# Window-maximum tiles of the attention stage: tile order, the layout of the masked-score buffer, and the size of the maxima buffer with its transpose

A Trainium2 kernel in raw Bass, reviewed for correctness before it was run.

## The reference

~~~python
import numpy as np
import jax
import jax.numpy as jnp
def _softmax(x, axis=-1):
    return jax.nn.softmax(x, axis=axis)
def _gelu(x):
    return jax.nn.gelu(x, approximate=True)
def _silu(x):
    return jax.nn.silu(x)
def _sigmoid(x):
    return jax.nn.sigmoid(x)
def _layernorm(x, axis=-1, eps=1e-05):
    m = jnp.mean(x, axis=axis, keepdims=True)
    v = jnp.var(x, axis=axis, keepdims=True)
    return (x - m) / jnp.sqrt(v + eps)
def _scatter_add(tgt, idx, src, axis=0):
    return tgt.at[idx].add(src)
def _segment_sum(src, seg, n):
    return jax.ops.segment_sum(src, seg, n)
kernel_name = 'mk_seq_preln_d1_jaxref_r4_96f8ed'
def setup_inputs(seed: int=0):
    np.random.seed(seed)
    _w = jnp.asarray
    def _L0_attn_setup():
        import jax, jax.numpy as jnp
        import numpy as np
        B, T, D = (2, 512, 256)
        H = 16
        HD = D // H
        WINDOW = 128
        N_GLOBAL = 1
        SCALE = 1.0 / np.sqrt(HD)
        def _attend_mask(T):
            idx = jnp.arange(T)
            dist = jnp.abs(idx[:, None] - idx[None, :])
            attend = dist <= WINDOW
            glb = idx < N_GLOBAL
            attend = attend | glb[:, None] | glb[None, :]
            return attend
        key = jax.random.key(seed)
        ks = jax.random.split(key, 5)
        scale_w = 1.0 / np.sqrt(D)
        return {'x': jax.random.normal(ks[0], (B, T, D), dtype=jnp.float32), 'Wq': jax.random.normal(ks[1], (D, D), dtype=jnp.float32) * scale_w, 'Wk': jax.random.normal(ks[2], (D, D), dtype=jnp.float32) * scale_w, 'Wv': jax.random.normal(ks[3], (D, D), dtype=jnp.float32) * scale_w, 'Wo': jax.random.normal(ks[4], (D, D), dtype=jnp.float32) * scale_w}
    _L0_attn_in = _L0_attn_setup()
    def _L0_ffn_setup():
        import jax, jax.numpy as jnp
        import numpy as np
        def _bitlinear(x, w_latent):
            scale = jax.lax.stop_gradient(jnp.clip(jnp.mean(jnp.abs(w_latent), axis=1, keepdims=True), 1e-05, None))
            tern = jnp.clip(jnp.round(w_latent / scale), -1.0, 1.0)
            w = w_latent + jax.lax.stop_gradient(tern - w_latent)
            return x @ (w * scale).T
        key = jax.random.key(seed)
        ks = jax.random.split(key, 6)
        dim, hidden, rank = (256, 1024, 16)
        B, S = (4, 1024)
        x = jax.random.normal(ks[0], (B, S, dim), dtype=jnp.float32)
        w_fc = 0.02 * jax.random.normal(ks[1], (hidden, dim), dtype=jnp.float32)
        w_proj = 0.02 * jax.random.normal(ks[2], (dim, hidden), dtype=jnp.float32)
        u = 0.02 * jax.random.normal(ks[3], (hidden, rank), dtype=jnp.float32)
        v = 0.02 * jax.random.normal(ks[4], (rank, dim), dtype=jnp.float32)
        fast_b = jax.random.normal(ks[5], (rank, rank), dtype=jnp.float32)
        gate = jnp.float32(0.05)
        return {'x': x, 'fast_b': fast_b, 'w_fc': w_fc, 'w_proj': w_proj, 'u': u, 'v': v, 'gate': gate}
    _L0_ffn_in = _L0_ffn_setup()
    _d = {'L0_attn_x': _L0_attn_in['x'], 'L0_attn_Wq': _L0_attn_in['Wq'], 'L0_attn_Wk': _L0_attn_in['Wk'], 'L0_attn_Wv': _L0_attn_in['Wv'], 'L0_attn_Wo': _L0_attn_in['Wo'], 'L0_ffn_fast_b': _L0_ffn_in['fast_b'], 'L0_ffn_w_fc': _L0_ffn_in['w_fc'], 'L0_ffn_w_proj': _L0_ffn_in['w_proj'], 'L0_ffn_u': _L0_ffn_in['u'], 'L0_ffn_v': _L0_ffn_in['v'], 'L0_ffn_gate': _L0_ffn_in['gate']}
    _x0 = _d['L0_attn_x']
    _d['L0_attn_x'] = jax.random.normal(jax.random.fold_in(jax.random.key(seed), 1), (4, 2048, 256), dtype=_x0.dtype)
    del _x0
    return _d
def reference(L0_attn_x, L0_attn_Wq, L0_attn_Wk, L0_attn_Wv, L0_attn_Wo, L0_ffn_fast_b, L0_ffn_w_fc, L0_ffn_w_proj, L0_ffn_u, L0_ffn_v, L0_ffn_gate):
    def _L0_attn_ref(x, Wq, Wk, Wv, Wo):
        import jax, jax.numpy as jnp
        import numpy as np
        B, T, D = (2, 512, 256)
        H = 16
        HD = D // H
        WINDOW = 128
        N_GLOBAL = 1
        SCALE = 1.0 / np.sqrt(HD)
        def _attend_mask(T):
            idx = jnp.arange(T)
            dist = jnp.abs(idx[:, None] - idx[None, :])
            attend = dist <= WINDOW
            glb = idx < N_GLOBAL
            attend = attend | glb[:, None] | glb[None, :]
            return attend
        Bb, Tt, Dd = x.shape
        q = (x @ Wq.T).reshape(Bb, Tt, H, HD).transpose(0, 2, 1, 3)
        k = (x @ Wk.T).reshape(Bb, Tt, H, HD).transpose(0, 2, 1, 3)
        v = (x @ Wv.T).reshape(Bb, Tt, H, HD).transpose(0, 2, 1, 3)
        attend = _attend_mask(Tt)
        logits = jnp.einsum('bhqd,bhkd->bhqk', q, k) * SCALE
        logits = jnp.where(attend[None, None, :, :], logits, -jnp.inf)
        weights = jax.nn.softmax(logits, axis=-1)
        weights = jnp.nan_to_num(weights)
        out = jnp.einsum('bhqk,bhkd->bhqd', weights, v)
        out = out.transpose(0, 2, 1, 3).reshape(Bb, Tt, Dd)
        return out @ Wo.T
    def _L0_ffn_ref(x, fast_b, w_fc, w_proj, u, v, gate):
        import jax, jax.numpy as jnp
        import numpy as np
        def _bitlinear(x, w_latent):
            scale = jax.lax.stop_gradient(jnp.clip(jnp.mean(jnp.abs(w_latent), axis=1, keepdims=True), 1e-05, None))
            tern = jnp.clip(jnp.round(w_latent / scale), -1.0, 1.0)
            w = w_latent + jax.lax.stop_gradient(tern - w_latent)
            return x @ (w * scale).T
        h = _bitlinear(x, w_fc) + gate * (x @ v.T @ fast_b.T @ u.T)
        r = jnp.maximum(h, 0.0)
        return _bitlinear(r * r, w_proj)
    x = L0_attn_x
    x = x + _L0_attn_ref(_layernorm(x, axis=-1), L0_attn_Wq, L0_attn_Wk, L0_attn_Wv, L0_attn_Wo)
    x = x + _L0_ffn_ref(_layernorm(x, axis=-1), L0_ffn_fast_b, L0_ffn_w_fc, L0_ffn_w_proj, L0_ffn_u, L0_ffn_v, L0_ffn_gate)
    return x
_drawn_inputs = setup_inputs
def setup_inputs(seed=0):
    import zlib
    import numpy as np
    out = dict(_drawn_inputs(seed))
    spreads = {}
    factors = {'L0_ffn_fast_b': 8.0, 'L0_ffn_u': 8.0, 'L0_ffn_v': 8.0}
    for name, (base, spread) in spreads.items():
        noise = np.random.default_rng([zlib.crc32(name.encode()), seed]).standard_normal(out[name].shape)
        drawn = base * np.exp(spread * noise) if base else spread * noise
        out[name] = jnp.asarray(drawn.astype(out[name].dtype))
    for name, factor in factors.items():
        out[name] = (out[name] * factor).astype(out[name].dtype)
    return out
~~~

## The kernel before

This version failed with a data race:

~~~text
RaceCondition: Single-core race (core 0)
WRITE(a_masked) without proper synchronization with prior op WRITE(a_masked) which is DVE instruction #421, but this WRITE is only synchronized with DVE instructions through #420.
Prior Instruction I-9486 : DVE TENSOR_TENSOR_REDUCE_ADD_MAX out=[dt.float32@a_masked_set:[[2338, 128], [1, 258]], dt.float32@a_max_set:[[512, 128], [1, 1]]] in=[dt.float32@a_turn0_set+130:[[512, 128], [1, 258]], dt.bfloat16@a_band_set+130:[[388, 128], [1, 258]], -300000000000000000000000000000000000000, 1] isa_opcode=174 verify=True op_name=TENSOR_TENSOR_REDUCE_ADD_MAX rd1_en=True subdim=0 shape=CustomDveShape.TTSS imm2=0.0 row=1 perf_max=0 stateful=False 
Current Instruction I-9489 : DVE TENSOR_TENSOR_REDUCE_ADD_MAX out=[dt.float32@a_masked_set+130:[[2338, 128], [1, 258]], dt.float32@a_max_set+8:[[512, 128], [1, 1]]] in=[dt.float32@a_turn1_set+130:[[512, 128], [1, 258]], dt.bfloat16@a_band_set+130:[[388, 128], [1, 258]], -300000000000000000000000000000000000000, 1] isa_opcode=174 verify=True op_name=TENSOR_TENSOR_REDUCE_ADD_MAX rd1_en=True subdim=0 shape=CustomDveShape.TTSS imm2=0.0 row=1 perf_max=0 stateful=False 
~~~

Parts that the change does not touch are left out, as marked.

~~~python
from contextlib import ExitStack
import numpy as np
import concourse.bass as bass
from concourse import mybir
ACT = mybir.ActivationFunctionType
ALU = mybir.AluOpType
AX = mybir.AxisListType
F32 = mybir.dt.float32
F32R = mybir.dt.float32r
BF16 = mybir.dt.bfloat16
P = 128
B, T, D = 4, 2048, 256
H, HD = 16, 16
HID = 1024
RANK = 16
MH = HID // P
N = B * T
KT = D // P
GT = 512
TB = GT // P
G = N // GT
GB = T // GT
VW = HD + 1
VROW = H * VW
EPS = 1e-5
QSCALE = 1.0 / float(np.sqrt(HD))
NEG = -3.0e38
ROUND = 4
DMA = 16
HIGH, LOW = 0, 1
PLACE = ({HIGH: 0, LOW: 1}, {LOW: 0, HIGH: 1})
PARTS = 2
SLOT_ROWS = 3 * HD
SHIFT_ROWS = 2
HEAD_ROWS = 64
PAIRS = 2
NQ = 4
UPG = H // NQ
UNITS = G * UPG
UPB = GB * UPG
P0_BUFS = 2 * UPG
KEY0 = 2
KPITCH = P + KEY0
KGT = TB * KPITCH
KROW = T // P * KPITCH
WINDOW = 3 * KPITCH - KEY0
# ... lines 47 to 85 left out
class Norm:
    def __init__(self, nc, ctx, name):
        def sb(n, shape):
            return ctx.enter_context(nc.sbuf_tensor(f"{name}_{n}", shape, F32))
# ... lines 90 to 97 left out
        self.s_step = ctx.enter_context(nc.semaphore(f"{name}_step"))
        self.s_sd = ctx.enter_context(nc.semaphore(f"{name}_sd"))
        self.s_back = ctx.enter_context(nc.semaphore(f"{name}_back"))
# ... lines 101 to 152 left out
def stage_project(nc, x, weights, q_dram, k_dram, va_dram, o_dram):
    NB, QR, VS = T // P, 32, VROW + VW
    with ExitStack() as ctx:
        def sb(name, shape, dt=F32):
            return ctx.enter_context(nc.sbuf_tensor(f"p_{name}", shape, dt))
        def sem(name):
            return ctx.enter_context(nc.semaphore(f"p_{name}"))
# ... lines 160 to 190 left out
        banks = [ctx.enter_context(nc.psum_tensor(f"p_bank{i}", [P, GT], F32)) for i in range(8)]
# ... lines 192 to 207 left out
        STORES = 2 * 2 * KT + 1
        MASKS = 3 * KT + 3 + 1 + B
# ... lines 210 to 212 left out
        LN, LT, LP = 1, 2, 3
        def part_of(q, u, part):
# ... lines 215 to 217 left out
            return k_parts[:, q.par, u - KT, place, :].rearrange("p (n e) -> p n e", e=KPITCH)[:, :, 0:P]
        def blocks(bank):
            return bank[:].rearrange("p (n e) -> p n e", e=P)
        block = ctx.enter_context(nc.Block())
# ... lines 222 to 285 left out
        def _(pe):
# ... lines 287 to 315 left out
            def body(at):
                def turn():
                    if q := at(LT):
                        pe.wait_ge(norm.s_back, norm.done(q))
# ... lines 320 to 345 left out
            pe.wait_ge(s_rv, 1)
            pe.transpose(turn_bank[0:B * H, 0:P], m_tok[:], ident[:]).then_inc(s_rpe, 1)
            pe.wait_ge(s_rv, 3)
            pe.matmul(over_bank[:, 0:B * H], ones[0:B * H, :], m_diag[:], start=True, stop=True).then_inc(s_rpe, 1)
# ... lines 350 to 359 left out
        def _(act):
# ... lines 361 to 379 left out
            def body(at):
                q = at(LP)
                if q:
                    wait(act, s_out[q.par], q.half * DMA * STORES)
                for u in range(2 * KT):
                    if q:
# ... lines 386 to 409 left out
        def _(dve):
# ... lines 411 to 455 left out
            def body(at):
                q = at(LP)
                for u in range(2 * KT):
# ... lines 459 to 474 left out
                    if u == 1 and (t := at(LN)):
                        dve.wait_ge(s_x[t.ring], (t.turn + 1) * DMA)
                        norm.front(dve, xb[:, t.ring], t)
                if q := at(LN):
# ... lines 479 to 482 left out
            dve.tensor_reduce(m_tok[:].rearrange("p (b h) -> p b h", b=B), s0_of.rearrange("p b n h -> p b h n"),
                              AX.X, ALU.max).then_inc(s_rv, 1)
            dve.wait_ge(s_rpe, 1)
            dve.tensor_reduce(m_neg[:], turn_bank[0:B * H, 0:P], AX.X, ALU.max, negate=True).then_inc(s_rv, 1)
            dve.wait_ge(s_rv, 2)
            dve.tensor_scalar(m_diag[:], ident[0:B * H, 0:B * H], m_neg[:, 0:1], None, ALU.mult).then_inc(s_rv, 1)
            dve.wait_ge(s_rpe, 2)
            for b in range(B):
# ... lines 491 to 503 left out
class Unit:
    def __init__(self, b, i):
        self.i, self.gi, self.hq = i, i // UPG, i % UPG
        self.n = b * UPB + i
        self.g = b * GB + self.gi
# ... lines 509 to 522 left out
            return Unit(b - 1, j + UPB)
        return at
    for i in range(UPB):
        body(step(0, i))
    with eng.Fori(1, B) as b:
        for i in range(UPB):
            body(step(b, i))
    for i in range(lags):
        body(step(B, i))
SCORE_TILES = ((0, 0, 1, 0, 3), (0, 3, 4, 3, 1),
               (1, 0, 0, 0, 2), (1, 2, 3, 2, 2),
               (2, 0, -1, 0, 1), (2, 1, 2, 1, 3))
HEAD_COLS = 3 * GT
CUT_AHEAD, CUT_BEHIND, CUT_STEP = 0, 2, 3
SUM_ORDER = (1, -1, 2, 4, 0, 3)
CHUNK = 2 * GT
CHUNKS = NQ * HEAD_COLS // CHUNK
TILES = NQ * TB
TURN_OF_M, TURN_OF_S, TURN_BANKS = 4, TILES + 1, 3
TURN_OF_TILE = tuple(j if j < TURN_OF_M else j + 1 for j in range(TILES))
TILE_OF_TURN = {k: j for j, k in enumerate(TURN_OF_TILE)}
TURNS = TILES + 2
assert TURNS % TURN_BANKS == 0
def head_of_tile(j):
    f, t, half = j // (2 * TB), j // 2 % TB, j % 2
    return half, f, t, (2 * half + f) * TB + t
def place_of_window(j):
    half, f, t, _ = head_of_tile(j)
    return ((f * TB + t) * 2 + half) * KPITCH
L_MAX, L_SHIFT, L_SCORE, L_SUM, L_OUT, L_STORE = 2, 3, 4, 5, 6, 7
AFTER_PAIR = (
    (("score", 0),), (("score", 1), ("M", 0)), (("sum", 0),), (("score", 2), ("sum", 1)),
    (("sum", 2),), (("score", 3), ("sum", 3)), (("score", 4), ("sum", 4)),
    (("score", 5), ("sum", 5), ("S", 0)))
def in_group(gi, kb):
    return not (gi == 0 and kb == -1) and not (gi == GB - 1 and kb == TB)
class Ahead:
    def __init__(self, nc, ctx, wo, fast_b, w_fc, w_proj, u, v, gate):
        def sb(name, shape, dt=F32):
            return ctx.enter_context(nc.sbuf_tensor(f"e_{name}", shape, dt))
        def sem(name):
            return ctx.enter_context(nc.semaphore(f"e_{name}"))
        self.nc, self.w_proj = nc, w_proj
        self.w1_in = sb("w1_in", [P, MH, D])
        self.wo_in = sb("wo_in", [P, KT, D])
        self.u_in = sb("u_in", [P, MH, RANK])
        self.v_in = sb("v_in", [RANK, D])
        self.fb_t = sb("fb_t", [RANK, RANK])
        self.gate_c = sb("gate", [P, 1])
        self.s_in, self.s_w1in = sem("weights_in"), sem("w1_in")
        self.sources = (
            (self.w1_in[:], w_fc.rearrange("(m p) k -> p m k", p=P), self.s_w1in),
            (self.u_in[:], u.rearrange("(m p) r -> p m r", p=P), self.s_in),
            (self.v_in[:], v, self.s_in),
            (self.gate_c[:], gate.rearrange("(a b) -> a b", a=1).to_broadcast((P, 1)), self.s_in),
            (self.wo_in[:], wo.rearrange("(m p) k -> p m k", p=P), self.s_in),
            (self.fb_t[:], fast_b.rearrange("a b -> b a"), self.s_in))
        self.WEIGHTS = len(self.sources) - 1
    def load_weights(self, sp):
        with self.nc.allow_non_contiguous_dma(reason="16 by 16, turned"):
            for dst, src, sem_in in self.sources:
                sp.dma_start(dst, src).then_inc(sem_in, DMA)
def stage_attend(nc, q_dram, k_dram, va_dram, o_dram, ahead):
    with ExitStack() as ctx:
        def sb(name, shape, dt=F32):
            return ctx.enter_context(nc.sbuf_tensor(f"a_{name}", shape, dt))
        def sem(name):
            return ctx.enter_context(nc.semaphore(f"a_{name}"))
        rows = SLOT_ROWS + SHIFT_ROWS
        kt = [sb(f"k{q}", [P, PAIRS, KROW], F32R) for q in range(UPG)]
        qw = [[sb(f"q{g}{q}", [P, PAIRS, GT], F32R) for q in range(UPG)] for g in range(2)]
        vw = sb("v", [P, 2, TB + 2, VROW])
        v0 = sb("v0", [P, VROW])
        ident = sb("ident", [P, P])
        band = sb("band", [P, WINDOW], BF16)
        gate0 = sb("gate0", [P, NQ, TB])
        masked = sb("masked", [P, (TILES - 1) * KPITCH + WINDOW])
        key0_of = masked[:, 0:TILES * KPITCH].rearrange("p (f t s e) -> p s f t e", f=PAIRS, t=TB, s=2)[:, :, :, :, P]
        mx = sb("max", [P, UPG, P])
        d0 = sb("d0", [P, 2, TILES])
        p0 = sb("p0", [P, P0_BUFS, NQ, TB])
        neg = sb("neg", [TILES, P])
        shift = sb("shift", [TILES, 2, SHIFT_ROWS, P], F32R)
        pe_w = sb("weights", [P, 2, NQ * HEAD_COLS])
        ones = pe_w[0:SHIFT_ROWS * PAIRS * GB, 0, 0:KGT]
        sums = sb("sums", [P, 2, GT])
        turned = sb("turned", [P, 2, TB, NQ, VW])
        t0 = sb("key0_part", [P, UPG, TB, NQ, HD])
        den = sb("den", [P, 2, TB, NQ])
        rden = sb("rden", [P, 2, TB, NQ])
        num = sb("num", [P, 2, TB, NQ, HD])
        ob = sb("o", [P, 2, TB, D])
        score = [ctx.enter_context(nc.psum_tensor(f"a_score{i}", [P, CHUNK], F32)) for i in range(2)]
        sum_bank = ctx.enter_context(nc.psum_tensor("a_sum", [P, GT], F32))
        turn = [ctx.enter_context(nc.psum_tensor(f"a_turn{i}", [P, GT], F32)) for i in range(TURN_BANKS)]
        s_init, s_pool, s_ones, s_ones_in = sem("init"), sem("pool_init"), sem("ones"), sem("ones_in")
        s_load = [[sem(f"qk_in{g}{q}") for q in range(UPG)] for g in range(2)]
        s_v, s_v0 = [sem("v_in0"), sem("v_in1")], [sem(f"v0_in{q}") for q in range(UPG)]
        s_row = [sem("row0"), sem("row1")]
        s_tile, s_tile_read = sem("tile"), sem("tile_read")
        s_m, s_m_read, s_s, s_s_read = sem("m"), sem("m_read"), sem("s"), sem("s_read")
        s_den = sem("den")
        s_d0, s_p0 = sem("d0"), sem("p0")
# ... lines 626 to 632 left out
        Q_LOADS, K_LOADS = 4, 4
        CHUNKS_OF = ((0, 1), (2,), (3,), ())
# ... lines 635 to 643 left out
        def _(sp):
            def body(at):
                if u := at(0):
                    wait(sp, s_score, (u.n - 2 * UPG) * CHUNKS + CHUNKS)
                    landed = s_load[u.gpar][u.hq]
                    for half in range(2):
                        r0, h0 = half * HEAD_ROWS, (u.hq * 2 + half) * HD
                        r1, r2 = r0 + PARTS * HD, r0 + SLOT_ROWS
                        for c in CHUNKS_OF[u.gi]:
                            src = k_dram[bass.ds(u.batch * GB + c, 1), h0:h0 + HD].rearrange("a r s f t -> (a r) s f t")
                            dst = kt[u.hq][:, :, c * KGT:(c + 1) * KGT].bitcast(F32)
                            sp.dma_start(dst[r0:r1], src.rearrange("r s f t -> (r s) f t")).then_inc(landed, DMA)
                            sp.dma_start(dst[r1:r2], src[:, PLACE[1][HIGH]]).then_inc(landed, DMA)
                        src = q_dram[bass.ds(u.g, 1), h0:h0 + HD].rearrange("a r s f t -> (a r) s f t")
                        dst = qw[u.gpar][u.hq][:].bitcast(F32)
                        sp.dma_start(dst[r0:r1], src.rearrange("r s f t -> (r s) f t")).then_inc(landed, DMA)
                        sp.dma_start(dst[r1:r2], src[:, PLACE[0][HIGH]]).then_inc(landed, DMA)
                if (u := at(0)) and isinstance(u.n, int) and u.n == UPG - 1:
                    sp.wait_ge(s_ones, 1)
                    for q in range(UPG):
                        for half in range(2):
                            r2 = half * HEAD_ROWS + SLOT_ROWS
                            sp.dma_start(kt[q][r2:r2 + SHIFT_ROWS].bitcast(F32).rearrange("s f (c e) -> s (f c) e", e=KGT),
                                         ones).then_inc(s_ones_in, DMA)
                if (u := at(L_MAX)) and u.hq == 0:
                    wait(sp, s_sum, (u.n - UPG * 2) + UPG)
                    lo, hi = window(u.gi)
                    sp.dma_start(vw[:, u.gpar, lo:hi, :],
                                 va_dram[bass.ds(u.g * GT + (lo - 1) * P, (hi - lo) * P), :]
                                 .rearrange("(w p) n -> p w n", p=P)).then_inc(s_v[u.gpar], DMA)
                if (u := at(L_SHIFT)) and u.gi == 0:
                    wait(sp, s_t0, u.n - UPG + 1)
                    cols = slice(u.hq * NQ * VW, (u.hq + 1) * NQ * VW)
                    sp.dma_start(v0[:, cols], va_dram[bass.ds(u.batch * T, 1), cols].to_broadcast((P, NQ * VW))
                                 ).then_inc(s_v0[u.hq], DMA)
                if u := at(L_SHIFT):
                    sp.wait_ge(s_shift, u.n + 1)
                    for half in range(2):
                        for part in range(SHIFT_ROWS):
                            row = half * HEAD_ROWS + SLOT_ROWS + part
                            sp.dma_start(qw[u.gpar][u.hq][row:row + 1].bitcast(F32).rearrange("s f (t q) -> s (f t) q", q=P),
                                         shift[half * PAIRS * TB:(half + 1) * PAIRS * TB, u.upar, part, :].bitcast(F32)
                                         ).then_inc(s_row[u.upar], DMA)
                last = (G - 1) * UPG
                if (u := at(L_SHIFT)) and isinstance(u.n, int) and u.n == last:
                    ahead.load_weights(sp)
                if (u := at(L_STORE)) and u.hq == UPG - 1:
                    sp.wait_ge(s_o, u.n + 1)
                    dst = o_dram[bass.ds(u.g * GT, GT), :].rearrange("(t p) d -> p t d", p=P)
# ... lines 693 to 701 left out
        def _(pool):
            pool.memset(ones, 1.0).then_inc(s_ones, 1)
            identity(pool, ident[:], s_pool)
            pool.memset(band[:], 0.0).then_inc(s_pool, 1)
            pool.wait_ge(s_pool, 3)
            pool.affine_select(out=band[:, 0:P], in_=band[:, 0:P], compare_op=ALU.is_ge, fill=NEG, base=0,
                               pattern=[[1, P]], channel_multiplier=-1)
            pool.affine_select(out=band[:, 2 * KPITCH:WINDOW], in_=band[:, 2 * KPITCH:WINDOW], compare_op=ALU.is_ge,
                               fill=NEG, base=0, pattern=[[-1, P]], channel_multiplier=1)
            pool.memset(gate0[:], 1.0).then_inc(s_pool, 1)
# ... lines 712 to 716 left out
            def cut_heads(u, f):
                exp_turn.wait(u.n * CHUNKS + (f + 1) * CHUNKS // 2)
                w = pe_w[:, u.upar].rearrange("p (f c q) -> p f c q", f=PAIRS, q=P)
                for first, sign in ((CUT_AHEAD, 1), (CUT_BEHIND, -1)):
                    cut = w[:, f, first::CUT_STEP, :]
                    ins = pool.affine_select(out=cut, in_=cut, compare_op=ALU.is_ge, fill=0.0, base=0,
                                             pattern=[[0, 2 * HEAD_COLS // P // CUT_STEP], [sign, P]],
                                             channel_multiplier=-sign)
                ins.then_inc(s_cut, 1)
            def body(at):
                if u := at(L_SCORE):
                    pool.wait_ge(s_p0, u.n + 1)
                    if u.gi == 0:
                        pool.tensor_tensor(p0[:, u.p0], p0[:, u.p0], gate0[:], ALU.mult).then_inc(s_gate, 1)
                        pool.wait_ge(s_gate, u.batch * UPG + u.hq + 1)
                        pool.wait_ge(s_v0[u.hq], (u.batch + 1) * DMA)
                    wait(pool, s_num, u.n - 3)
                    values = v0[:, u.hq * NQ * VW:(u.hq + 1) * NQ * VW].rearrange("p (h e) -> p h e", h=NQ)
                    pool.tensor_tensor(
                        t0[:, u.hq], values[:, :, 0:HD].unsqueeze(1).broadcast_to([P, TB, NQ, HD]),
                        p0[:, u.p0].rearrange("p h t -> p t h").unsqueeze(3).broadcast_to([P, TB, NQ, HD]),
                        ALU.mult).then_inc(s_t0, 1)
                if u := at(L_STORE):
                    pool.wait_ge(s_s_read, u.n + 1)
                    pool.tensor_tensor(num[:, u.upar], turned[:, u.upar, :, :, 0:HD], t0[:, u.hq], ALU.add
                                       ).then_inc(s_num, 1)
                if u := at(L_SHIFT):
                    pool.wait_ge(s_m_read, u.n + 1)
                    pool.tensor_tensor(shift[:, u.upar, LOW, :], neg[:], shift[:, u.upar, HIGH, :].bitcast(F32),
                                       ALU.subtract).then_inc(s_shift, 1)
                if u := at(L_SCORE):
                    for f in range(PAIRS):
                        cut_heads(u, f)
                if u := at(L_STORE):
                    pool.wait_ge(s_num, u.n + 1)
                    pool.wait_ge(s_rden, u.n + 1)
                    if u.hq == 0:
                        wait(pool, s_out[u.gpar], stored(u))
                    o = ob[:, u.gpar].rearrange("p t (h e) -> p t h e", e=HD)[:, :, u.hq * NQ:(u.hq + 1) * NQ, :]
                    pool.tensor_tensor(o, num[:, u.upar], rden[:, u.upar].unsqueeze(3).broadcast_to([P, TB, NQ, HD]),
                                       ALU.mult).then_inc(s_o, 1)
            march(pool, body, L_STORE)
        @block.tensor
        def _(pe):
            pe.wait_ge(s_init, 4)
            pe.wait_ge(s_pool, 2)
            def body(at):
                um, ux, us, up, uo = at(L_SHIFT), at(L_MAX), at(L_SCORE), at(L_SUM), at(L_OUT)
                def bank_read(k):
                    before = k - TURN_BANKS
                    if before + TURNS == TURN_OF_S:
                        if uo:
                            wait(pe, s_s_read, uo.n)
                    elif before < 0:
                        if ux:
                            wait(pe, s_tile_read, (ux.n - 1) * TILES + TILE_OF_TURN[before + TURNS] + 1)
                    elif before == TURN_OF_M and um:
                        pe.wait_ge(s_m_read, um.n + 1)
                    elif ux:
                        tile = TILE_OF_TURN.get(before, TILE_OF_TURN.get(before - TURN_BANKS))
                        pe.wait_ge(s_tile_read, ux.n * TILES + tile + 1)
                    else:
                        pe.wait_ge(s_tile_read, UNITS * TILES)
                        if k == TURN_OF_S:
                            pe.wait_ge(s_s_read, uo.n)
                def maxima_turned():
                    if um:
                        pe.wait_ge(s_d0, um.n + 1)
                        bank_read(TURN_OF_M)
                        pe.transpose(turn[TURN_OF_M % TURN_BANKS][:, 0:P], mx[:, um.hq, :], ident[:]
                                     ).then_inc(s_m, 1)
                def sums_turned():
                    if uo:
                        pe.wait_ge(s_sumout, uo.n + 1)
                        bank_read(TURN_OF_S)
                        for t in range(TB):
                            ins = pe.transpose(turn[TURN_OF_S % TURN_BANKS][:, t * P:t * P + P],
                                               sums[:, uo.upar, t * P:t * P + P], ident[:])
                        ins.then_inc(s_s, 1)
                def max_pair(i):
                    if not ux:
                        return
                    if i == 0:
                        pe.wait_ge(s_load[ux.gpar][ux.hq], loaded(ux))
                    for j in (2 * i, 2 * i + 1):
                        bank_read(TURN_OF_TILE[j])
                    for j in (2 * i, 2 * i + 1):
                        half, f, t, _ = head_of_tile(j)
                        lo = KPITCH if ux.gi == 0 and t == 0 else 0
                        hi = 2 * KPITCH - KEY0 if ux.gi == GB - 1 and t == TB - 1 else WINDOW
                        k0, r0 = (ux.gi * TB + t - 1) * KPITCH, half * HEAD_ROWS
                        pe.matmul(turn[TURN_OF_TILE[j] % TURN_BANKS][:, lo:hi],
                                  qw[ux.gpar][ux.hq][r0:r0 + SLOT_ROWS, f, t * P:t * P + P],
                                  kt[ux.hq][r0:r0 + SLOT_ROWS, f, k0 + lo:k0 + hi],
                                  start=True, stop=True).then_inc(s_tile, 1)
                def score_chunk(c):
                    if not us:
                        return
                    if c == 0:
                        if isinstance(us.n, int) and us.n == 0:
                            pe.wait_ge(s_ones_in, 2 * UPG * DMA)
                        pe.wait_ge(s_row[us.upar], (us.uhalf + 1) * DMA * 2 * SHIFT_ROWS)
                    wait(pe, s_exp, us.n * CHUNKS + c - 1)
                    f, third = c // 3, c % 3
                    tiles = [x for x in SCORE_TILES if x[0] == third and in_group(us.gi, x[2])]
                    for _, col, kb, qb, m in tiles:
                        k0 = (us.gi * TB + kb) * KPITCH
                        for half in range(2):
                            r0 = half * HEAD_ROWS
                            ins = pe.matmul(
                                score[c % 2][:, half * GT + col * P:half * GT + (col + m) * P],
                                kt[us.hq][r0:r0 + rows, f, k0:k0 + P],
                                qw[us.gpar][us.hq][r0:r0 + rows, f, qb * P:(qb + m) * P], start=True, stop=True)
                    ins.then_inc(s_score, 1)
                def sum_block(o):
# ... lines 832 to 834 left out
                    if o == 0:
                        pe.wait_ge(s_cut, up.n * 2 + 2)
                        wait(pe, s_sumout, up.n)
                        if up.hq == 0:
                            pe.wait_ge(s_v[up.gpar], (up.ghalf + 1) * DMA)
                    if in_group(up.gi, kb):
                        third, col, _, qb, m = [x for x in SCORE_TILES if x[2] == kb][0]
                        for j in range(NQ):
                            c0 = (j % PAIRS * 2 + j // PAIRS) * HEAD_COLS + third * GT + col * P
                            h = up.hq * NQ + j
                            ins = pe.matmul(sum_bank[32 * j:32 * j + VW, qb * P:(qb + m) * P],
                                            vw[:, up.gpar, kb + 1, h * VW:h * VW + VW],
                                            pe_w[:, up.upar, c0:c0 + m * P], start=(o == 0),
                                            stop=(o == len(SUM_ORDER) - 1), skip_group_check=True)
                        if o == len(SUM_ORDER) - 1:
                            ins.then_inc(s_sum, 1)
                for i in range(TILES // 2):
                    max_pair(i)
                    for kind, n in AFTER_PAIR[i]:
# ... lines 854 to 863 left out
        def _(act):
            def body(at):
                if u := at(L_STORE):
# ... lines 867 to 869 left out
                    act.activation(turned[:, u.upar],
                                   turn[TURN_OF_S % TURN_BANKS][:].rearrange("p (t h e) -> p t h e", t=TB, h=NQ)
                                   [:, :, :, 0:VW], ACT.Copy).then_inc(s_s_read, 1)
                if u := at(L_OUT):
# ... lines 874 to 877 left out
                for c in range(CHUNKS):
                    if us:
                        act.wait_ge(s_score, us.n * CHUNKS + c + 1)
                        if c == 0:
                            wait(act, s_sum, us.n - 1)
                        f, third = c // 3, c % 3
                        heads = pe_w[:, us.upar].rearrange("p (f s c) -> p f s c", s=2, f=PAIRS)[:, f]
                        act.activation(heads[:, :, third * GT:(third + 1) * GT],
                                       score[c % 2][:].rearrange("p (s q) -> p s q", s=2), ACT.Exp).then_inc(s_exp, 1)
                    if ud and c == 0:
                        act.wait_ge(s_d0, ud.n + 1)
                        wait(act, s_den, ud.n + 1 - P0_BUFS)
                        act.activation(p0[:, ud.p0].rearrange("p h t -> p (h t)"), d0[:, ud.upar, :], ACT.Exp
                                       ).then_inc(s_p0, 1)
                    if ud and c == 1:
                        t_in = turn[TURN_OF_M % TURN_BANKS][0:TILES, 0:P]
                        wait(act, s_row[ud.upar], ud.uhalf * DMA * 2 * SHIFT_ROWS)
                        wait(act, s_shift, ud.n)
                        act.wait_ge(s_m, ud.n + 1)
                        act.activation(shift[:, ud.upar, HIGH, :], t_in, ACT.Copy, scale=-1.0)
                        act.activation(neg[:], t_in, ACT.Copy, scale=-1.0).then_inc(s_m_read, 1)
            march(act, body, L_STORE)
        @block.vector
        def _(dve):
            dve.memset(score[0][:], 0.0).then_inc(s_init, 1)
            dve.memset(score[1][:], 0.0).then_inc(s_init, 1)
            dve.memset(sum_bank[:], 0.0).then_inc(s_init, 1)
            dve.memset(mx[:], 0.0).then_inc(s_init, 1)
            dve.wait_ge(s_init, 4)
            dve.wait_ge(s_pool, 5)
            tile_turn = Turn(dve, s_tile, "tile_turn", 1)
            def body(at):
                ux, uo = at(L_MAX), at(L_STORE)
                for j in range(TILES):
                    if ux:
                        bank = turn[TURN_OF_TILE[j] % TURN_BANKS]
                        _, _, t, c = head_of_tile(j)
                        lo = KPITCH if ux.gi == 0 and t == 0 else 0
                        hi = 2 * KPITCH - KEY0 if ux.gi == GB - 1 and t == TB - 1 else WINDOW
                        first = place_of_window(j)
                        if j == 0:
                            wait(dve, s_d0, ux.n)
                        tile_turn.wait(ux.n * TILES + j + 1)
                        dve.tensor_tensor_reduce(
                            out=masked[:, first:first + hi - lo], in0=bank[:, lo:hi],
                            in1=band[:, lo:hi], scale=1.0, scalar=NEG, op0=ALU.add, op1=ALU.max,
                            accum_out=mx[:, ux.hq, c:c + 1]).then_inc(s_tile_read, 1)
                if uo:
                    wait(dve, s_o, uo.n - 1)
                    dve.wait_ge(s_s_read, uo.n + 1)
                    dve.tensor_tensor(den[:, uo.upar], turned[:, uo.upar, :, :, HD],
                                      p0[:, uo.p0].rearrange("p h t -> p t h"), ALU.add).then_inc(s_den, 1)
                if ux:
                    dve.wait_ge(s_tile_read, ux.n * TILES + TILES)
                    wait(dve, s_p0, ux.n - 1)
                    dve.tensor_tensor(d0[:, ux.upar, :].rearrange("p (s f t) -> p s f t", s=2, f=PAIRS), key0_of,
                                      mx[:, ux.hq, 0:TILES].rearrange("p (s f t) -> p s f t", s=2, f=PAIRS),
                                      ALU.subtract).then_inc(s_d0, 1)
                if uo:
                    dve.wait_ge(s_den, uo.n + 1)
                    dve.reciprocal(rden[:, uo.upar], den[:, uo.upar]).then_inc(s_rden, 1)
            march(dve, body, L_STORE)
class Weights:
    def __init__(self, nc, ctx):
        def sb(name, shape, dt=F32):
            return ctx.enter_context(nc.sbuf_tensor(f"w_{name}", shape, dt))
        self.ident = sb("ident", [P, P])
        self.wo_hi, self.wo_lo = sb("wo_hi", [P, KT, D], F32R), sb("wo_lo", [P, KT, D], F32R)
        self.w1_hi, self.w1_lo = sb("w1_hi", [P, KT, HID], F32R), sb("w1_lo", [P, KT, HID], F32R)
        self.w2_t = sb("w2_t", [P, MH, D], F32R)
        self.mag_row = sb("mag_row", [P, 2 * D])
def stage_weights(nc, ahead, weights):
    with ExitStack() as ctx:
        def sb(name, shape, dt=F32):
            return ctx.enter_context(nc.sbuf_tensor(f"z_{name}", shape, dt))
        def sem(name):
            return ctx.enter_context(nc.semaphore(f"z_{name}"))
        wo_in, w1_in, u_in, fb_t, v_in, gate_c = (
            ahead.wo_in, ahead.w1_in, ahead.u_in, ahead.fb_t, ahead.v_in, ahead.gate_c)
        s_in, s_w1in, WEIGHTS = ahead.s_in, ahead.s_w1in, ahead.WEIGHTS
        w1_low = sb("w1_low", [P, MH, D])
# ... lines 959 to 968 left out
        low_v = sb("low_v", [P, D])
        ident, wo_hi, wo_lo, w1_hi, w1_lo, w2_t, mag_row = (
            weights.ident, weights.wo_hi, weights.wo_lo, weights.w1_hi, weights.w1_lo, weights.w2_t, weights.mag_row)
        psum = ctx.enter_context(nc.psum_tensor("z_psum", [P, 8, GT], F32))
        banks = [psum[:, i, :] for i in range(8)]
# ... lines 974 to 982 left out
        def _(pool):
            identity(pool, ident[:], s_wpool)
            block_mask(pool, tile_of[:], MH, RANK, 0, [s_wpool, 2])
        @block.vector
        def _(dve):
            def ternary(w, tern, mag, half, nhalf, width, n, steps, terns):
                dve.tensor_reduce(mag[:], w[:], AX.X, ALU.add, apply_absolute_value=True).then_inc(s_scale, 1)
                dve.wait_ge(s_scale, steps + 1)
                dve.tensor_scalar(mag[:], mag[:], 1.0 / width, 1e-5, ALU.mult, ALU.max).then_inc(s_scale, 1)
                dve.wait_ge(s_scale, steps + 2)
                dve.tensor_scalar(half[:], mag[:], 0.5, None, ALU.mult)
                dve.tensor_scalar(nhalf[:], mag[:], -0.5, None, ALU.mult).then_inc(s_scale, 1)
                dve.wait_ge(s_scale, steps + 3)
# ... lines 996 to 998 left out
                for m in range(n):
                    ins = dve.scalar_tensor_tensor(out=tern[:, m, :], in0=w[:, m, :], scalar=half[:, m:m + 1],
                                                   in1=tern[:, m, :], op0=ALU.is_gt, op1=ALU.subtract)
                    ins.then_inc(s_tern, 1)
# ... lines 1003 to 1022 left out
            for m in range(KT):
                ins = dve.tensor_scalar(mag_diag[:, m, :], ident[:], mag2[:, m:m + 1], None, ALU.mult)
            ins.then_inc(s_mag, 1)
            for n in range(4):
# ... lines 1027 to 1050 left out
        def _(pe):
# ... lines 1052 to 1057 left out
            ins.then_inc(s_pt, 1)
            pe.transpose(banks[1][:, 0:P], u_in[:].rearrange("p m r -> p (m r)"), ident[:]).then_inc(s_pt, 1)
            pe.wait_ge(s_prep, 1)
            pe.matmul(banks[2][:, 0:D], fb_rep[:].rearrange("a m b -> a (m b)"), v_in[:],
# ... lines 1062 to 1094 left out
def stage_feed(nc, x, o_dram, weights, out):
    with ExitStack() as ctx:
        def sb(name, shape, dt=F32):
            return ctx.enter_context(nc.sbuf_tensor(f"f_{name}", shape, dt))
        def sem(name):
            return ctx.enter_context(nc.semaphore(f"f_{name}"))
# ... lines 1101 to 1111 left out
        banks = [ctx.enter_context(nc.psum_tensor(f"f_bank{i}", [P, GT], F32)) for i in range(8)]
# ... lines 1113 to 1123 left out
        LA, LX, LF, LB = 1, 2, 3, 4
        TURN_O, ACT_O, DVE_O = 2, 2, 2
        @block.sync
        def _(sp):
            def body(at):
# ... lines 1129 to 1132 left out
                if q := at(0):
                    wait(sp, s_ot, (q.g - 2) * KT + KT)
                    sp.dma_start(ob[:, q.par], o_dram[bass.ds(q.g * GT, GT), :]
                                 .rearrange("(t p) d -> p t d", p=P)).then_inc(s_o[q.par], DMA)
                    wait(sp, s_out[q.ring], q.turn * DMA)
                    sp.dma_start(xb[:, q.ring], x_v[bass.ds(q.g, 1)].rearrange("a p t d -> (a p) t d")
                                 ).then_inc(s_x[q.ring], DMA)
# ... lines 1140 to 1153 left out
        def _(pe):
            def body(at):
                qa, qx, qf, qb = at(LA), at(LX), at(LF), at(LB)
                def turn_o():
                    if not qa:
                        return
                    pe.wait_ge(s_o[qa.par], (qa.half + 1) * DMA)
                    for k in range(KT):
                        if isinstance(qa.g, int) and qa.g < 2:
# ... lines 1163 to 1257 left out
        def _(dve):
# ... lines 1259 to 1264 left out
            def body(at):
# ... lines 1266 to 1293 left out
                if qa:
                    dve.wait_ge(s_x[qa.ring], (qa.turn + 1) * DMA)
                    for c in range(2):
                        dve.wait_ge(s_a, qa.g * 2 + c + 1)
# ... lines 1298 to 1300 left out
def layer(nc, x, wq, wk, wv, wo, fast_b, w_fc, w_proj, u, v, gate, out):
    q_dram = nc.dram_tensor("q_parts", [G, H // PAIRS * HD, PARTS, PAIRS, GT], F32, kind="Internal").ap()
    k_dram = nc.dram_tensor("k_parts", [G, H // PAIRS * HD, PARTS, PAIRS, KGT], F32, kind="Internal").ap()
    va_dram = nc.dram_tensor("v_ones", [N, VROW], F32, kind="Internal").ap()
    o_dram = nc.dram_tensor("attention", [N, D], F32, kind="Internal").ap()
# ... lines 1306 to 1312 left out
_INS = ["x", "Wq", "Wk", "Wv", "Wo", "fast_b", "w_fc", "w_proj", "u", "v", "gate"]
def kernel(**inputs):
# ... lines 1315 to 1318 left out
    for name in _INS:
# ... lines 1320 to 1324 left out
        args.append(nc.dram_tensor(f"in_{name}", a.shape, mybir.dt.from_np(a.dtype), kind="ExternalInput").ap())
    out = nc.dram_tensor("out", (B, T, D), F32, kind="ExternalOutput").ap()
# ... lines 1327 to 1330 left out
~~~

## The change

The windows that the vector engine writes into `masked` overlap, so that key 0's score for every tile ends up at a fixed pitch and one strided view can read it. The change gives each of the four heads its own row and walks tiles with the query block outermost. Windows that overlap are then four or more tiles apart, and the wait for the PSUM turn bank already orders them. The maxima buffer shrinks from 128 columns per unit slot to the 16 in use, which drops its initial memset and narrows its transpose.

~~~diff
--- before.py
+++ after.py
@@ -543,13 +543,11 @@
 TILE_OF_TURN = {k: j for j, k in enumerate(TURN_OF_TILE)}
 TURNS = TILES + 2
 assert TURNS % TURN_BANKS == 0
 def head_of_tile(j):
-    f, t, half = j // (2 * TB), j // 2 % TB, j % 2
+    t, f, half = j // (2 * PAIRS), j // 2 % PAIRS, j % 2
     return half, f, t, (2 * half + f) * TB + t
-def place_of_window(j):
-    half, f, t, _ = head_of_tile(j)
-    return ((f * TB + t) * 2 + half) * KPITCH
+MASKED = (TB - 1) * KPITCH + WINDOW
 L_MAX, L_SHIFT, L_SCORE, L_SUM, L_OUT, L_STORE = 2, 3, 4, 5, 6, 7
 AFTER_PAIR = (
     (("score", 0),), (("score", 1), ("M", 0)), (("sum", 0),), (("score", 2), ("sum", 1)),
     (("sum", 2),), (("score", 3), ("sum", 3)), (("score", 4), ("sum", 4)),
@@ -595,11 +593,11 @@
         v0 = sb("v0", [P, VROW])
         ident = sb("ident", [P, P])
         band = sb("band", [P, WINDOW], BF16)
         gate0 = sb("gate0", [P, NQ, TB])
-        masked = sb("masked", [P, (TILES - 1) * KPITCH + WINDOW])
-        key0_of = masked[:, 0:TILES * KPITCH].rearrange("p (f t s e) -> p s f t e", f=PAIRS, t=TB, s=2)[:, :, :, :, P]
-        mx = sb("max", [P, UPG, P])
+        masked = sb("masked", [P, 2, PAIRS, MASKED])
+        key0_of = masked[:, :, :, 0:TB * KPITCH].rearrange("p s f (t e) -> p s f t e", e=KPITCH)[:, :, :, :, P]
+        mx = sb("max", [P, UPG, TILES])
         d0 = sb("d0", [P, 2, TILES])
         p0 = sb("p0", [P, P0_BUFS, NQ, TB])
         neg = sb("neg", [TILES, P])
         shift = sb("shift", [TILES, 2, SHIFT_ROWS, P], F32R)
@@ -757,9 +755,9 @@
                                        ALU.mult).then_inc(s_o, 1)
             march(pool, body, L_STORE)
         @block.tensor
         def _(pe):
-            pe.wait_ge(s_init, 4)
+            pe.wait_ge(s_init, 3)
             pe.wait_ge(s_pool, 2)
             def body(at):
                 um, ux, us, up, uo = at(L_SHIFT), at(L_MAX), at(L_SCORE), at(L_SUM), at(L_OUT)
                 def bank_read(k):
@@ -782,9 +780,9 @@
                 def maxima_turned():
                     if um:
                         pe.wait_ge(s_d0, um.n + 1)
                         bank_read(TURN_OF_M)
-                        pe.transpose(turn[TURN_OF_M % TURN_BANKS][:, 0:P], mx[:, um.hq, :], ident[:]
+                        pe.transpose(turn[TURN_OF_M % TURN_BANKS][0:TILES, 0:P], mx[:, um.hq, :], ident[:]
                                      ).then_inc(s_m, 1)
                 def sums_turned():
                     if uo:
                         pe.wait_ge(s_sumout, uo.n + 1)
@@ -901,26 +899,24 @@
         def _(dve):
             dve.memset(score[0][:], 0.0).then_inc(s_init, 1)
             dve.memset(score[1][:], 0.0).then_inc(s_init, 1)
             dve.memset(sum_bank[:], 0.0).then_inc(s_init, 1)
-            dve.memset(mx[:], 0.0).then_inc(s_init, 1)
-            dve.wait_ge(s_init, 4)
+            dve.wait_ge(s_init, 3)
             dve.wait_ge(s_pool, 5)
             tile_turn = Turn(dve, s_tile, "tile_turn", 1)
             def body(at):
                 ux, uo = at(L_MAX), at(L_STORE)
                 for j in range(TILES):
                     if ux:
                         bank = turn[TURN_OF_TILE[j] % TURN_BANKS]
-                        _, _, t, c = head_of_tile(j)
+                        half, f, t, c = head_of_tile(j)
                         lo = KPITCH if ux.gi == 0 and t == 0 else 0
                         hi = 2 * KPITCH - KEY0 if ux.gi == GB - 1 and t == TB - 1 else WINDOW
-                        first = place_of_window(j)
                         if j == 0:
                             wait(dve, s_d0, ux.n)
                         tile_turn.wait(ux.n * TILES + j + 1)
                         dve.tensor_tensor_reduce(
-                            out=masked[:, first:first + hi - lo], in0=bank[:, lo:hi],
+                            out=masked[:, half, f, t * KPITCH:t * KPITCH + hi - lo], in0=bank[:, lo:hi],
                             in1=band[:, lo:hi], scale=1.0, scalar=NEG, op0=ALU.add, op1=ALU.max,
                             accum_out=mx[:, ux.hq, c:c + 1]).then_inc(s_tile_read, 1)
                 if uo:
                     wait(dve, s_o, uo.n - 1)
@@ -930,9 +926,9 @@
                 if ux:
                     dve.wait_ge(s_tile_read, ux.n * TILES + TILES)
                     wait(dve, s_p0, ux.n - 1)
                     dve.tensor_tensor(d0[:, ux.upar, :].rearrange("p (s f t) -> p s f t", s=2, f=PAIRS), key0_of,
-                                      mx[:, ux.hq, 0:TILES].rearrange("p (s f t) -> p s f t", s=2, f=PAIRS),
+                                      mx[:, ux.hq, :].rearrange("p (s f t) -> p s f t", s=2, f=PAIRS),
                                       ALU.subtract).then_inc(s_d0, 1)
                 if uo:
                     dve.wait_ge(s_den, uo.n + 1)
                     dve.reciprocal(rden[:, uo.upar], den[:, uo.upar]).then_inc(s_rden, 1)
~~~

## The check

The check is the build for the chip, then a run in the instruction-level simulator with its race detector on. The run must end, and the outputs must be finite and agree with the reference within bounds. The ways it can end:

A. it passes
B. a data race: two accesses to the same memory (SBUF, PSUM or DRAM) that nothing orders, a PSUM bank conflict among them
C. a semaphore race: a wait that different increments can meet, or an increment or clear that is not ordered with a wait and can change what the wait sees
D. deadlock or hang: instructions wait on each other for ever, whether the build finds the cycle, the simulator stops, or the run times out
E. NaN or inf turns up in an output or on the way
F. wrong values: finite, but they differ from the reference by more than the check allows
G. a read of memory that was never written or still holds another tile's data, or an access out of bounds
H. the build refuses the kernel: no space, an operand or instruction that the hardware rules do not allow, or a check of the builder such as low-precision accumulation
I. the chip stops the program with an error

## The review, before the run

**`masked`, write against write.** Tile (half, f, t) now writes `masked[:, half, f, t * KPITCH:...]`, at most 388 columns at pitch 130. Within a row, t overlaps t+1 and t+2. It does not overlap t+3, because 390 > 387. With `t, f, half = j // (2 * PAIRS), j // 2 % PAIRS, j % 2`, overlapping tiles are 4 or 8 apart in j.

The vector engine has no direct wait on itself between tiles. The order runs through PE: `bank_read` waits on `s_tile_read` before both matmuls of a pair, and the vector engine then waits on `s_tile`. Tile j needs `s_tile_read` at n·16+j−3 to cover tile j−4.
- Tiles 4 and 5 use turns 5 and 6, behind tiles 2 and 3. The wait is 4; 1 and 2 are needed.
- Tiles 6 and 7 use turns 7 and 8. Turn 7 waits for M and turn 8 waits for tile 4. The wait is 5; 3 and 4 are needed.
- Tiles 8/9, 10/11, 12/13 and 14/15 wait for 7, 9, 11 and 13. The largest needs are 6, 8, 10 and 12.

Every overlap is closed. Without `um`, turn 7 falls back to tile 1, and turn 8 still supplies the 5.

**`masked`, read and reuse.** The d0 subtraction waits for `ux.n * TILES + TILES`. The next unit's tile 0 has `wait(dve, s_d0, ux.n)`, so the reader finishes before the rewrite.

**Key-0 positions.** Position t·130+128 is covered only by windows t−1 and t. Window t−2 ends just before it, and window t+1 starts at t·130+130. Since t increases with j, tile t writes last. At the first block `lo = KPITCH`, so column 128 of the output is bank column 258, also a key-0 column. Band is zero there. At the last block 258 columns still include column 128. Row end: 390+388 = 778 = `MASKED`. The view has shape (s, f, t), matching d0 and `mx`, where c = (2·half+f)·TB+t.

**`mx`.** All 16 columns of a slot are written before they are read, so the memset is not needed. PE's transpose waits for `s_d0`. The slot returns four units later, behind an `s_tile` increment from a matmul issued after that transpose.

**Narrow transpose.** A [128, 16] input gives [16, 128], and ACT reads only `[0:TILES, 0:P]`. The projection stage already transposes a 64-column input the same way. The Trainium skill's "PSUM — Partial Sum Buffer" says a start clears written-bits only in the quadrants written. Later tile matmuls all use `start=True`, so nothing depends on the other partitions.

**`s_init`.** Three memsets remain, and both visible waits ask for 3. A forgotten wait for 4 in an omitted line would hang; none is visible.

**PSUM turns and progress.** The pair still holds both halves of one f and t, in different banks. Turn numbers do not depend on what a tile means. M and S waits are unchanged, and a walk through one step finds no cycle between PE, ACT, vector and pool.

**Space.** This deserves the least trust. `masked` grows from 9352 to 12448 bytes per partition and `mx` shrinks from 2048 to 256, a net gain of 1304. The attention stage sums to about 200744 bytes: kt 66560, pe_w 49152, qw 32768, vw 13056, masked 12448, o 8192, the rest about 18.6 KB. `Ahead` adds 11844, giving 212588. The skill's "SBUF — State Buffer" leaves about 208 KiB, or 212992. Roughly 400 bytes remain before alignment padding and any builder constants. With 32-byte alignment the padding is about 52 bytes, so it should fit. Without the smaller `mx` it would not.

**Numerics.** The arithmetic per tile is the same; only tile order and addresses changed.

**Residual.** The earlier version stopped at its second tile, so later parts of the attention stage have no recorded run behind them. The visible waits on `p0`, `t0`, `shift`, `vw` and `kt` reuse were traced and hold.

Chances: A 0.68, B 0.09, C 0.01, D 0.03, E 0.02, F 0.05, G 0.02, H 0.09, I 0.01.

Forecast: A

## The result

The version deadlocked.

~~~text
DeadlockException: Deadlock detected!
simulate(): machine quiescent with 43 timeline(s) still parked — deadlock:
  core 0 I-11428: parked on SemWait { wait: SyncWait { sync_type: semaphore, id: 138, ant_name: Some("e_w1_in"), wait_mode: sem_ge_imm, wait_value: Some(16), wait_reg: None }, receive_overhead_ns: 7 }
  core 0 I-11430: parked on DeviceAcquire { device: Engine { engine: DVE, component: WAIT_STAGE }, role: OTHER, parts: DeviceParts { mask: 65535, mode: 0 } }
  core 0 I-11432: parked on DeviceAcquire { device: Engine { engine: DVE, component: WAIT_STAGE }, role: OTHER, parts: DeviceParts { mask: 65535, mode: 0 } }
  core 0 I-11433: parked on DeviceAcquire { device: Engine { engine: DVE, component: WAIT_STAGE }, role: OTHER, parts: DeviceParts { mask: 65535, mode: 0 } }
  core 0 I-11435: parked on DeviceAcquire { device: Engine { engine: DVE, component: WAIT_STAGE }, role: OTHER, parts: DeviceParts { mask: 65535, mode: 0 } }
  core 0 I-11436: parked on DeviceAcquire { device: Engine { engine: DVE, component: WAIT_STAGE }, role: OTHER, parts: DeviceParts { mask: 65535, mode: 0 } }
  core 0 I-11437: parked on DeviceAcquire { device: Engine { engine: DVE, component: WAIT_STAGE }, role: OTHER, parts: DeviceParts { mask: 65535, mode: 0 } }
  core 0 I-11438: parked on DeviceAcquire { device: Engine { engine: DVE, component: WAIT_STAGE }, role: OTHER, parts: DeviceParts { mask: 65535, mode: 0 } }
  core 0 I-11439: parked on DeviceAcquire { device: Engine { engine: DVE, component: WAIT_STAGE }, role: OTHER, parts: DeviceParts { mask: 65535, mode: 0 } }
  core 0 I-11444: parked on DeviceAcquire { device: Engine { engine: DVE, component: ISSUE_QUEUE }, role: OTHER, parts: DeviceParts { mask: 65535, mode: 0 } }
  core 0 I-11498: parked on SemWait { wait: SyncWait { sync_type: semaphore, id: 185, ant_name: Some("z_prep_turned"), wait_mode: sem_ge_imm, wait_value: Some(1), wait_reg: None }, receive_overhead_ns: 8 }
  core 0 I-11500: parked on DeviceAcquire { device: Engine { engine: Activation, component: WAIT_STAGE }, role: OTHER, parts: DeviceParts { mask: 65535, mode: 0 } }
  core 0 I-11502: parked on DeviceAcquire { device: Engine { engine: Activation, component: WAIT_STAGE }, role: OTHER, parts: DeviceParts { mask: 65535, mode: 0 } }
  core 0 I-11503: parked on DeviceAcquire { device: Engine { engine: Activation, component: WAIT_STAGE }, role: OTHER, parts: DeviceParts { mask: 65535, mode: 0 } }
  core 0 I-11504: parked on DeviceAcquire { device: Engine { engine: Activation, compone
~~~

## The repair

A later version passed the same check. Against the failing version:

~~~diff
--- before.py
+++ after.py
@@ -676,20 +676,19 @@
                                  ).then_inc(s_v0[u.hq], DMA)
                 if u := at(L_SHIFT):
                     sp.wait_ge(s_shift, u.n + 1)
                     for half in range(2):
                         for part in range(SHIFT_ROWS):
                             row = half * HEAD_ROWS + SLOT_ROWS + part
                             sp.dma_start(qw[u.gpar][u.hq][row:row + 1].bitcast(F32).rearrange("s f (t q) -> s (f t) q", q=P),
                                          shift[half * PAIRS * TB:(half + 1) * PAIRS * TB, u.upar, part, :].bitcast(F32)
                                          ).then_inc(s_row[u.upar], DMA)
-                last = (G - 1) * UPG
-                if (u := at(L_SHIFT)) and isinstance(u.n, int) and u.n == last:
+                if (u := at(L_SHIFT)) and isinstance(u.n, int) and u.n == UNITS - 1:
                     ahead.load_weights(sp)
                 if (u := at(L_STORE)) and u.hq == UPG - 1:
                     sp.wait_ge(s_o, u.n + 1)
                     dst = o_dram[bass.ds(u.g * GT, GT), :].rearrange("(t p) d -> p t d", p=P)
                     if u.gi == 0:
                         sp.dma_start(dst[1:P, 0], ob[1:P, u.gpar, 0]).then_inc(s_out[u.gpar], DMA)
                         sp.dma_start(dst[:, 1:TB], ob[:, u.gpar, 1:TB]).then_inc(s_out[u.gpar], DMA)
                     else:
                         sp.dma_start(dst, ob[:, u.gpar]).then_inc(s_out[u.gpar], DMA)
~~~

## Why

The weights that `load_weights` should bring in are never loaded. The faulty lines are in the SP body of `stage_attend`, outside the change under review:

`last = (G - 1) * UPG`
`if (u := at(L_SHIFT)) and isinstance(u.n, int) and u.n == last:`
`ahead.load_weights(sp)`

N is 8192, so `G` is 16, `GB` is 4, `UPG` is 4, `UPB` is 16 and `UNITS` is 64. `last` is therefore 15 · 4 = 60.

A unit's number is `b * UPB + i`. The march function builds the body in three pieces: `body(step(0, i))` for 16 steps, the same 16 steps inside `eng.Fori(1, B)`, and `body(step(B, i))` for the tail. Inside `Fori`, `b` is a runtime value, so `u.n` is not a Python int. The head of `step` is left out. `return Unit(b - 1, j + UPB)` fits j being the step minus the lag.

With `L_SHIFT` = 3, the units whose number is an int are:
- First piece: steps 3 to 15 give 0 to 12.
- Tail: steps 0 to 2 give batch 3, j + 16 = 13 to 15, which are 61, 62 and 63.

Unit 60 is j = 12 of batch 3, at step 15 of the last `Fori` trip. There `isinstance(u.n, int)` is false. The condition never holds while the program is built, so none of the six `dma_start` calls in `load_weights` is emitted.

In code order, the missing producer belongs to SP in `stage_attend`. The waiter comes later: `stage_weights` takes `s_in, s_w1in, WEIGHTS` from `ahead`, and `ternary` on the vector engine reduces a weight matrix. The waiter parks on `e_w1_in` at 16, one DMA's increment, which nothing in the program supplies. This is not a cycle, and there is no holder instruction to wait for. The other listed DVE entries are parked on that engine's wait stage or issue queue.

ACT is parked on `z_prep_turned` at 1. That semaphore's declaration and any PE waits before its transposes are left out. PE transposes `u_in`, which `load_weights` also fills, so the same cause is likely, but the cut-off message does not show it.

The repair changes the test to `u.n == UNITS - 1`, which is 63. That number is an int in the tail at step 2 and in no other emitted step, so the loads are emitted exactly once. `e_w1_in` then receives 16 and `s_in` receives 5 · 16, matching `WEIGHTS` = 5. This cures the cause, because the data now arrives as well as the increments. Removing the name `last` is the other half of the same edit. By the same count 61 or 62 would also emit the loads once (not run).

The lines of the reviewed change have nothing to do with the deadlock. The new tile order, the four-row `masked`, the 16-column `mx`, the narrow transpose and `s_init` at 3 all stand in the version that passed. The failing run reports no race, and its vector engine had reached the weights wait.

The version before the change has the same `last` lines. It stopped at the race first, so it never showed the deadlock. What it would do past the race was not run.

## On a chip

It would do harm on a chip: the built program contains none of the loads in `load_weights`, so the vector engine would wait on a semaphore that nothing increments and the execute would end in a timeout. This rests on the code and on the Trainium skill's "Debugging Trainium Hangs", which lists an unsatisfiable set of semaphore waits as a cause of kernel hangs.

## The review in hindsight

The review forecast a pass and gave D 0.03. The step that fell short is "M and S waits are unchanged, and a walk through one step finds no cycle between PE, ACT, vector and pool." It holds as far as it goes: it looked for a cycle inside one step, but left SP out and did not check that every increment waited for is emitted at least once.

The space count included `Ahead`'s 11844 bytes, yet nothing asked whether those buffers are ever filled. The actual wait on `s_w1in` is in left-out lines, but `stage_weights` visibly takes that semaphore from `ahead`, and its only visible increments are in `load_weights`. Evaluating that call's guard, 60 against the int unit numbers 0 to 12 and 61 to 63 at lag 3, shows that it never fires.

The residual note was right that "later parts of the attention stage have no recorded run behind them". The list traced after it, "`p0`, `t0`, `shift`, `vw` and `kt` reuse", stopped short of the weight loads.

The verdicts on `masked`, `mx`, the transpose, `s_init` and space were right. Those lines all stand in the version that passed.

## What to carry to other kernels

When a one-time action is guarded by a test at build time, such as `isinstance(u.n, int) and u.n == last`, list the values the test can see: prologue, runtime loop and tail, each shifted by the lag. With such an int test, a target that falls inside the runtime loop emits nothing, and a later stage that waits on the action then waits for ever without any cycle. When a change cures a failure that came early, review the unchanged code behind that point as if it were new, since the failing run did not reach it. For each semaphore that is waited on, count the increments actually emitted.
